# A change to a kernel

A Trainium2 kernel in raw Bass for eight cores. Each change is traced through the code before it is run; then its result is given, and at the end why.

## The inputs

From the reference program:

~~~python
kernel_name = 'mk_sandwich_d1_jaxref_2048_b9e46c'
def setup_inputs(seed: int = 0):
    np.random.seed(seed)
    _w = jnp.asarray
    def _L0_attn_setup():
        import jax, jax.numpy as jnp
        import numpy as np
        B, N, E, H = (1, 4096, 2048, 16)
        D = E // H
        DEGREE = 4
        LN_EPS = 1e-05
        ROPE_BASE = 10000.0
        def rope_cos_sin(n, d):
            inv_freq = 1.0 / ROPE_BASE ** (jnp.arange(0, d, 2, dtype=jnp.float32) / d)
            t = jnp.arange(n, dtype=jnp.float32)[:, None] * inv_freq[None, :]
            return (jnp.cos(t), jnp.sin(t))
        def apply_rope(x, cos, sin):
            x1, x2 = jnp.split(x, 2, axis=-1)
            c = cos[None, :, None, :]
            s = sin[None, :, None, :]
            return jnp.concatenate([x1 * c - x2 * s, x1 * s + x2 * c], axis=-1)
        def layernorm(x, scale, bias, eps=LN_EPS):
            m = jnp.mean(x, axis=-1, keepdims=True)
            v = jnp.var(x, axis=-1, keepdims=True)
            return (x - m) * jax.lax.rsqrt(v + eps) * scale + bias
        def polynomial_attention(q, k, v, degree, is_causal):
            a = jnp.einsum('bhnd,bhmd->bhnm', q, k) ** degree
            if is_causal:
                a = jnp.tril(a)
            denom = jnp.sum(a, axis=-1, keepdims=True)
            return jnp.einsum('bhnm,bhmd->bhnd', a / denom, v)
        key = jax.random.key(seed)
        k0, k1, k2 = jax.random.split(key, 3)
        x = jax.random.normal(k0, (B, N, E), dtype=jnp.float32)
        w_qkv = jax.random.normal(k1, (E, 3 * E), dtype=jnp.float32) * (1.0 / np.sqrt(E))
        w_out = jax.random.normal(k2, (E, E), dtype=jnp.float32) * (1.0 / np.sqrt(E))
        ln_scale = jnp.ones((D,), dtype=jnp.float32)
        ln_bias = jnp.zeros((D,), dtype=jnp.float32)
        return {'x': x, 'w_qkv': w_qkv, 'w_out': w_out, 'ln_scale': ln_scale, 'ln_bias': ln_bias}
    _L0_attn_in = _L0_attn_setup()
    def _L0_ffn_setup():
        import jax, jax.numpy as jnp
        import numpy as np
        def binarize_weight(w):
            alpha = jnp.mean(jnp.abs(w), axis=tuple(range(1, w.ndim)), keepdims=True)
            bw = jnp.where(w >= 0, 1.0, -1.0) * alpha
            return jax.lax.stop_gradient(bw - w) + w
        key = jax.random.key(seed)
        k1, k2, k3 = jax.random.split(key, 3)
        in_features, out_features = (2048, 2048)
        x = jax.random.normal(k1, (8, 2048, in_features), dtype=jnp.float32)
        std = np.sqrt(2.0 / out_features).astype(np.float32)
        weight = jax.random.normal(k2, (out_features, in_features), dtype=jnp.float32) * std
        bias = jax.random.normal(k3, (out_features,), dtype=jnp.float32) * 0.01
        return {'x': x, 'weight': weight, 'bias': bias}
    _L0_ffn_in = _L0_ffn_setup()
    _d = {
        "L0_attn_x": _L0_attn_in["x"],
        "L0_attn_w_qkv": _L0_attn_in["w_qkv"],
        "L0_attn_w_out": _L0_attn_in["w_out"],
        "L0_attn_ln_scale": _L0_attn_in["ln_scale"],
        "L0_attn_ln_bias": _L0_attn_in["ln_bias"],
        "L0_ffn_weight": _L0_ffn_in["weight"],
        "L0_ffn_bias": _L0_ffn_in["bias"],
    }
    _x0 = _d["L0_attn_x"]
    _d["L0_attn_x"] = jax.random.normal(jax.random.fold_in(jax.random.key(seed), 1), (8, 2048, 2048), dtype=_x0.dtype)
    del _x0
    return _d
~~~

## The kernel

This version passes the check below. Parts that the changes do not touch are left out, as marked.

~~~python
import contextlib
import numpy as np
import ml_dtypes
import concourse.bass as bass
import concourse.mybir as mybir
from concourse.ap import AP
# ... lines 7 to 12 stand in the diff
N = 2048
E = 2048
H = 16
D = 128
MC = 16
KC = 16
# ... lines 19 to 24 stand in the diff
    t = np.arange(N, dtype=np.float32)[:, None] * inv[None, :]
    cos = np.cos(t).astype(np.float32)
    sin = np.sin(t).astype(np.float32)
# ... lines 28 to 38 left out
    def wait_ge(self, sem, value):
        if value > self.top.get(sem.name, 0):
            self.eng.wait_ge(sem, value)
            self.top[sem.name] = value
# ... lines 43 to 85 left out
def build_nc():
    nc = bass.Bass("TRN2", target_bir_lowering=False)
    xh = nc.dram_tensor("xb", [N, E], F32, kind="ExternalInput")
    wqkv = nc.dram_tensor("wqkv", [E, 3 * E], F32, kind="ExternalInput")
# ... lines 90 to 105 stand in the diff
            return TE(nc.semaphore(name))
# ... lines 107 to 116 stand in the diff
        with contextlib.ExitStack() as sA:
            TA = sA.enter_context
            CT = TA(nc.sbuf_tensor("CT", [128, MC * 128], BF16))
# ... lines 120 to 123 left out
            OUTH = [TA(nc.sbuf_tensor(f"OUTH{i}", [128, N], BF16)) for i in range(2)]
            AFM = [TA(nc.sbuf_tensor(f"AFM{i}", [128, N], BF16)) for i in range(2)]
# ... lines 126 to 132 stand in the diff
            T2 = [TA(nc.sbuf_tensor(f"T2{i}", [128, 256], F32)) for i in range(2)]
            SUMS = TA(nc.sbuf_tensor("SUMS", [128, 32], F32))
            SS = TA(nc.sbuf_tensor("SS", [128, 32], F32))
# ... lines 136 to 139 left out
            QN = TA(nc.sbuf_tensor("QN", [128, MC * 256], BF16))
            P4S = [TA(nc.sbuf_tensor(f"P4S{i}", [128, 128], F32)) for i in range(4)]
            QFM = [TA(nc.sbuf_tensor(f"QFM{i}", [128, N], BF16)) for i in range(2)]
# ... lines 143 to 186 stand in the diff
        d_w = [[sem(f"d_w{i}_{k}") for k in range(3)] for i in range(2)]
        d_qk = [sem(f"d_qk{k}") for k in range(2)]
# ... lines 189 to 241 stand in the diff
            v.tensor_scalar(S[:, b0 + 2:b0 + 3], S[:, b0:b0 + 1], cp(C_I2048), None,
                            AOT.mult, AOT.bypass).then_inc(stp, 1)
            v.tensor_scalar(S[:, b0 + 3:b0 + 4], S[:, b0 + 1:b0 + 2], cp(C_I2048), None,
                            AOT.mult, AOT.bypass).then_inc(stp, 1)
            w.wait_ge(stp, base + 1)
            v.tensor_tensor(S[:, b0 + 4:b0 + 5], S[:, b0 + 2:b0 + 3],
                            S[:, b0 + 2:b0 + 3], AOT.mult).then_inc(stp, 1)
            w.wait_ge(stp, base + 3)
            v.tensor_tensor(S[:, b0 + 4:b0 + 5], S[:, b0 + 3:b0 + 4],
                            S[:, b0 + 4:b0 + 5], AOT.subtract).then_inc(stp, 1)
            w.wait_ge(dev, nth + 1)
            v.reciprocal(S[:, b0 + 6:b0 + 7], S[:, b0 + 5:b0 + 6]).then_inc(stp, 1)
            w.wait_ge(stp, base + 5)
        def ln_root_s(w, s, S, b0, stp, base, dev):
            w.wait_ge(stp, base + 4)
            s.activation(S[:, b0 + 5:b0 + 6], S[:, b0 + 4:b0 + 5], ACTF.Sqrt,
                         bias=cp(C_EPS)).then_inc(dev, 1)
        def pv_unit_t(w, t, h, i, j):
            u = unit(h, i, j)
            par = h % 2
# ... lines 262 to 279 left out
        def tensor_program(t):
            w = Seen(t)
            for kind, h, a, b in steps():
                if kind == "qkv":
# ... lines 284 to 288 left out
                    for kc in range(KC):
                        mm = t.matmul(
# ... lines 291 to 295 left out
                elif kind == "s":
                    i, j = a, b
                    par, u = h % 2, unit(h, i, j)
# ... lines 299 to 306 left out
                        pv_unit_t(w, t, h, i, j - LAG)
                elif kind == "end":
# ... lines 309 to 343 stand in the diff
                             (C_I2048, 1.0 / 2048.0), (C_EPS, EPS),
                             (C_TWO, 2.0), (C_ONE, 1.0)]:
                v.memset(CP[:, col:col + 1], val).then_inc(consts, 1)
# ... lines 347 to 359 stand in the diff
                v.tensor_scalar(LNC[b][:], XB[b][:], XS[:, 2:3], XS[:, 6:7],
                                AOT.subtract, AOT.mult).then_inc(lnc, 1)
# ... lines 362 to 368 stand in the diff
                    m, n = a, h * 16 + a
                    b = m % 2
                    w.wait_ge(pq, n + 1)
                    v.tensor_tensor(T1[b][:], PQ[b][:, 0:256],
                                    AP(CT, m * 128, [[MC * 128, 128], [0, 2], [1, 128]]),
                                    AOT.mult).then_inc(t1s, 1)
# ... lines 375 to 419 left out
                elif kind == "end":
# ... lines 421 to 427 left out
                    w.wait_ge(d_at[par], 16 * (h // 2))
                    for sub in range(4):
                        blk = i * 4 + sub
                        bank, off = sub // 2, 256 * (sub % 2)
                        v.tensor_scalar(OUTH[par][:, blk * 128:(blk + 1) * 128],
                                        PV[bank][:, off:off + 128],
                                        RINV[par][:, blk:blk + 1], None,
                                        AOT.mult, AOT.bypass).then_inc(oh, 1)
                elif kind == "fwsign":
# ... lines 437 to 496 stand in the diff
            for c in range(MC):
                ln_root_s(w, s, XS, 0, xst, 7 * c + 2, xsd)
            w.wait_ge(d_gam, 16)
            w.wait_ge(d_bet, 16)
            for kind, h, a, bb in steps():
                par = h % 2
                if kind == "qkv":
                    m, n = a, h * 16 + a
                    w.wait_ge(hst, 5 * h)
                    for k in range(2):
# ... lines 507 to 510 left out
                        s.activation(P4S[col % 4][:], QR[:, o:o + 128], ACTF.Square,
                                     accum_out=SS[:, col:col + 1]).then_inc(sq, 1)
# ... lines 513 to 515 left out
                elif kind == "final":
                    for k, fm in ((0, QFM), (1, KFM)):
                        w.wait_ge(d_qk[k], 16 * (h + 1))
                        s.activation(fm[par][:], fm[par][:], ACTF.Identity, bias=BET[:],
                                     scale=GAM[:]).then_inc(qf, 1)
                elif kind == "s":
# ... lines 522 to 529 left out
                    s.activation(S4B[u % 6][:, 0:nj], S2B[u % 4][:, 0:nj],
                                 ACTF.Square).then_inc(s4, 1)
                elif kind == "end":
# ... lines 533 to 535 left out
                    s.activation(RINV[par][:, i * 4:i * 4 + 4], DEN[par][:, i * 4:i * 4 + 4],
                                 ACTF.Ln).then_inc(lnd, 1)
                    w.wait_ge(lnd, 4 * h + i + 1)
# ... lines 539 to 600 stand in the diff
                        ).then_inc(d_st, 16)
            g.dma_start(out=TRI[:], in_=trih.ap()).then_inc(d_tri, 16)
# ... lines 603 to 606 left out
            for kind, h, a, b in steps():
                par = h % 2
                if kind == "wload":
                    w.wait_ge(pq, 16 * (h - 1))
                    for k, off in enumerate((h * 128, E + h * 128, 2 * E + h * 128)):
                        g.dma_start(out=AP(WH[par], k * 128,
                                           [[KC * 384, 128], [384, 16], [1, 128]]),
                                    in_=AP(wqkv, off, [[3 * E, 128], [3 * E * 128, 16],
# ... lines 615 to 698 stand in the diff
                b = c % 2
                w.wait_ge(lnc, c + 1)
                y.dma_start_transpose(
                    AP(LNXT, c * 128, [[KC * N, 128], [N, 16], [1, 128]]),
                    AP(LNC[b], 0, [[E, 128], [128, 16], [1, 128]])).then_inc(d_xt[b], 16)
            for kind, h, a, b in steps():
                par = h % 2
                if kind == "final":
                    w.wait_ge(qn, 32 * (h + 1))
                    w.wait_ge(ps, 40 * (h - 1))
                    for k, fm in ((0, QFM), (1, KFM)):
                        y.dma_start_transpose(
                            AP(fm[par], 0, [[N, 128], [128, 16], [1, 128]]),
                            QN[:, k * N:(k + 1) * N]).then_inc(d_qk[k], 16)
                elif kind == "spill":
                    w.wait_ge(oh, 16 * (h + 1))
                    w.wait_ge(d_as[par], 16 * (h // 2))
                    y.dma_start_transpose(
# ... lines 717 to 759 stand in the diff
            tensor_program(t)
        @block.vector
# ... lines 762 to 774 left out
def kernel(L0_attn_x, L0_attn_w_qkv, L0_attn_w_out, L0_attn_ln_scale,
# ... lines 776 to 781 left out
    base = {
        "wqkv": np.ascontiguousarray(np.asarray(L0_attn_w_qkv, np.float32)),
# ... lines 784 to 790 stand in the diff
    in_maps = [dict(base, xb=np.ascontiguousarray(x[b])) for b in range(8)]
    res = run_bass_kernel_spmd(nc, in_maps, core_ids=list(range(8)))
    return np.stack([np.asarray(res.results[b]["out"], np.float32)
                     for b in range(8)], axis=0)
~~~

## The check

Each version is built for the chip and then run in the instruction-level simulator with its race detector on. The run must end, and the outputs must be finite and agree with the reference within bounds. A version can fail by a data race, a semaphore race, a deadlock, NaN or inf, wrong values, a read of memory that it has not written, or a refusal by the build. The simulator fills memory that was never written with NaN and refuses most reads of bytes that still belong to an earlier tile.

## Change 1, to the kernel above

~~~diff
--- before.py
+++ after.py
@@ -7,6 +7,7 @@
 from concourse.bass_utils import run_bass_kernel_spmd
 F32 = mybir.dt.float32
 BF16 = mybir.dt.bfloat16
+FP8 = mybir.dt.float8e4
 AOT = mybir.AluOpType
 ACTF = mybir.ActivationFunctionType
 AX = mybir.AxisListType
@@ -19,6 +20,7 @@
 NB = 4
 EPS = 1e-5
 LAG = 4
+BLAG = 2
 SHIFT = 3
 def host_consts():
     inv = 1.0 / (10000.0 ** (np.arange(0, D, 2, dtype=np.float32) / D))
@@ -90,16 +92,14 @@
     wout = nc.dram_tensor("wout", [E, E], F32, kind="ExternalInput")
     gam = nc.dram_tensor("gam", [D], F32, kind="ExternalInput")
     bet = nc.dram_tensor("bet", [D], F32, kind="ExternalInput")
-    fw = nc.dram_tensor("fw", [E, E], F32, kind="ExternalInput")
+    fwt = nc.dram_tensor("fwt", [E, E], F32, kind="ExternalInput")
     fb = nc.dram_tensor("fb", [E], F32, kind="ExternalInput")
     ctabh = nc.dram_tensor("ctab", [N, D], BF16, kind="ExternalInput")
     stabh = nc.dram_tensor("stab", [N, D], BF16, kind="ExternalInput")
     trih = nc.dram_tensor("tri", [128, 128], BF16, kind="ExternalInput")
     out_h = nc.dram_tensor("out", [N, E], F32, kind="ExternalOutput")
-    attnt_h = nc.dram_tensor("attnt_sc", [E, N], BF16, kind="Internal")
-    out1_h = nc.dram_tensor("out1_sc", [N, E], F32, kind="Internal")
-    lnx2t_h = nc.dram_tensor("lnx2t_sc", [E, N], BF16, kind="Internal")
-    swt_h = nc.dram_tensor("swt_sc", [E, N], BF16, kind="Internal")
+    attn_h = nc.dram_tensor("attn_sc", [MC, 128, H, 128], BF16, kind="Internal")
+    sgn_h = nc.dram_tensor("sgn_sc", [E, E], FP8, kind="Internal")
     with contextlib.ExitStack() as top:
         TE = top.enter_context
         def sem(name):
@@ -107,10 +107,9 @@
         LNXT = TE(nc.sbuf_tensor("LNXT", [128, KC * N], BF16))
         GAM = TE(nc.sbuf_tensor("GAM", [128, 1], F32))
         BET = TE(nc.sbuf_tensor("BET", [128, 1], F32))
-        BIASF = TE(nc.sbuf_tensor("BIASF", [128, 16], F32))
         CP = TE(nc.sbuf_tensor("CP", [128, 8], F32))
-        ALPHA = TE(nc.sbuf_tensor("ALPHA", [128, 16], F32))
-        ALPHACC = TE(nc.sbuf_tensor("ALPHACC", [128, 16], F32))
+        ACC = TE(nc.sbuf_tensor("ACC", [128, E], F32))
+        ONE = TE(nc.sbuf_tensor("ONE", [128, 128], F32))
         C_ZERO, C_I128, C_I2048, C_EPS, C_TWO, C_ONE = 0, 1, 2, 3, 4, 5
         def cp(col):
             return CP[:, col:col + 1]
@@ -126,7 +125,6 @@
             XB = [TA(nc.sbuf_tensor(f"XB{i}", [128, E], F32)) for i in range(2)]
             LNC = [TA(nc.sbuf_tensor(f"LNC{i}", [128, E], BF16)) for i in range(2)]
             XS = TA(nc.sbuf_tensor("XS", [128, 8], F32))
-            SCR = TA(nc.sbuf_tensor("SCR", [128, E], BF16))
             WH = [TA(nc.sbuf_tensor(f"WH{i}", [128, KC * 384], BF16)) for i in range(2)]
             QR = TA(nc.sbuf_tensor("QR", [128, MC * 256], F32))
             T1 = [TA(nc.sbuf_tensor(f"T1{i}", [128, 256], F32)) for i in range(2)]
@@ -143,44 +141,40 @@
             KFM = [TA(nc.sbuf_tensor(f"KFM{i}", [128, N], BF16)) for i in range(2)]
             VPAD = [TA(nc.sbuf_tensor(f"VPAD{i}", [128, MC * 129], BF16))
                     for i in range(2)]
-            S2B = [TA(nc.sbuf_tensor(f"S2B{i}", [128, 512], BF16)) for i in range(4)]
             S4B = [TA(nc.sbuf_tensor(f"S4B{i}", [128, 512], BF16)) for i in range(6)]
             PQ = [TA(nc.psum_tensor(f"PQ{i}", [128, 512], F32)) for i in range(2)]
             PS = [TA(nc.psum_tensor(f"PS{i}", [128, 512], F32)) for i in range(4)]
             PV = [TA(nc.psum_tensor(f"PV{i}", [128, 512], F32)) for i in range(2)]
             XB0B = XB[0].bitcast(BF16)
             XB1B = XB[1].bitcast(BF16)
+            S2B = [XB1B[:, i * 512:(i + 1) * 512] for i in range(4)]
+            XB0E = XB[0].bitcast(FP8)
+            XB0U = XB[0].bitcast(mybir.dt.uint16)
+            XB1U = XB[1].bitcast(mybir.dt.uint16)
         with contextlib.ExitStack() as sB:
             TB = sB.enter_context
-            ATK = [TB(nc.sbuf_tensor(f"ATK{i}", [128, KC * 512], BF16))
-                   for i in range(2)]
-            XB2 = [TB(nc.sbuf_tensor(f"XB2{i}", [128, E], F32)) for i in range(4)]
-            APJT = [TB(nc.sbuf_tensor(f"APJT{i}", [128, 512], BF16))
-                    for i in range(4)]
-            APJ = [TB(nc.sbuf_tensor(f"APJ{i}", [128, 4 * E], BF16))
-                   for i in range(2)]
-            SCB = TB(nc.sbuf_tensor("SCB", [128, E], BF16))
-            O1 = [TB(nc.sbuf_tensor(f"O1{i}", [128, E], F32)) for i in range(2)]
-            LN2C = [TB(nc.sbuf_tensor(f"LN2C{i}", [128, E], BF16))
-                    for i in range(2)]
-            L2F = [TB(nc.sbuf_tensor(f"L2F{i}", [128, KC * 128], BF16))
-                   for i in range(2)]
-            BS = TB(nc.sbuf_tensor("BS", [128, 32], F32))
-            PB = [TB(nc.psum_tensor(f"PB{i}", [128, 512], F32)) for i in range(4)]
-        with contextlib.ExitStack() as sC:
-            TC = sC.enter_context
-            LX = [TC(nc.sbuf_tensor(f"LX{i}", [128, KC * 512], BF16))
-                  for i in range(2)]
-            YTT = [TC(nc.sbuf_tensor(f"YTT{i}", [128, 512], BF16))
-                   for i in range(4)]
-            YTM = [TC(nc.sbuf_tensor(f"YTM{i}", [128, 4 * E], BF16))
-                   for i in range(2)]
-            O1R = [TC(nc.sbuf_tensor(f"O1R{i}", [128, E], F32)) for i in range(4)]
-            OC = [TC(nc.sbuf_tensor(f"OC{i}", [128, E], F32)) for i in range(2)]
-            SCC = TC(nc.sbuf_tensor("SCC", [128, E], BF16))
-            CS = TC(nc.sbuf_tensor("CS", [128, 32], F32))
-            PC = [TC(nc.psum_tensor(f"PC{i}", [128, 512], F32)) for i in range(4)]
+            SW = TB(nc.sbuf_tensor("SW", [128, KC * E], FP8))
+            X = [TB(nc.sbuf_tensor(f"X{i}", [128, E], F32)) for i in range(5)]
+            Y = TB(nc.sbuf_tensor("Y", [128, E], F32))
+            ALPHB = TB(nc.sbuf_tensor("ALPHB", [128, E], F32))
+            JUNK = TB(nc.sbuf_tensor("JUNK", [128, E], BF16))
+            LN2C = [TB(nc.sbuf_tensor(f"LN2C{i}", [128, E], BF16)) for i in range(2)]
+            L2F = [TB(nc.sbuf_tensor(f"L2F{i}", [128, E], BF16)) for i in range(3)]
+            AT = [TB(nc.sbuf_tensor(f"AT{i}", [128, H * 128], BF16)) for i in range(3)]
+            BST = TB(nc.sbuf_tensor("BST", [128, 24], F32))
+            OST = TB(nc.sbuf_tensor("OST", [128, 24], F32))
+            BM = [TB(nc.sbuf_tensor(f"BM{i}", [128, 8], F32)) for i in range(5)]
+            OM = [TB(nc.sbuf_tensor(f"OM{i}", [128, 8], F32)) for i in range(2)]
+            CM = [TB(nc.sbuf_tensor(f"CM{i}", [128, 8], F32)) for i in range(2)]
+            PB = TB(nc.psum_tensor("PB", [128, E], F32))
+            PC = TB(nc.psum_tensor("PC", [128, E], F32))
         d_gam, d_bet, d_bias = sem("d_gam"), sem("d_bet"), sem("d_bias")
+        d_sw = sem("d_sw")
+        d_wo = [sem(f"d_wo{i}") for i in range(4)]
+        d_ar = [sem(f"d_ar{i}") for i in range(3)]
+        d_xr = [sem(f"d_xr{i}") for i in range(5)]
+        d_l2 = [sem(f"d_l2{i}") for i in range(3)]
+        d_out = [sem(f"d_out{i}") for i in range(5)]
         d_ct, d_st, d_tri = sem("d_ct"), sem("d_st"), sem("d_tri")
         d_x = [sem(f"d_x{i}") for i in range(2)]
         d_xt = [sem(f"d_xt{i}") for i in range(2)]
@@ -189,53 +183,35 @@
         d_at = [sem(f"d_at{i}") for i in range(2)]
         d_as = [sem(f"d_as{i}") for i in range(2)]
         d_fw = [sem(f"d_fw{i}") for i in range(2)]
-        d_ft, d_fs = sem("d_ft"), sem("d_fs")
-        d_wo, d_sw = sem("d_wo"), sem("d_sw")
-        d_atk = [sem(f"d_atk{i}") for i in range(2)]
-        d_xb2 = [sem(f"d_xb2{i}") for i in range(4)]
-        d_pjt = [sem(f"d_pjt{i}") for i in range(4)]
-        d_o1 = [sem(f"d_o1{i}") for i in range(2)]
-        d_l2t = [sem(f"d_l2t{i}") for i in range(2)]
-        d_l2s = [sem(f"d_l2s{i}") for i in range(2)]
-        d_lx = [sem(f"d_lx{i}") for i in range(2)]
-        d_o1r = [sem(f"d_o1r{i}") for i in range(4)]
-        d_yt = [sem(f"d_yt{i}") for i in range(4)]
-        d_out = [sem(f"d_out{i}") for i in range(2)]
+        d_fs = [sem(f"d_fs{i}") for i in range(2)]
         consts, ones = sem("consts"), sem("ones")
         xst, xsd, lnc = sem("xst"), sem("xsd"), sem("lnc")
         pq, t1s, t2s, vp, qr = sem("pq"), sem("t1s"), sem("t2s"), sem("vp"), sem("qr")
         sq, hst, hsd, qn, qf = sem("sq"), sem("hst"), sem("hsd"), sem("qn"), sem("qf")
         ps, s2, s4, tri, pvd = sem("ps"), sem("s2"), sem("s4"), sem("tri"), sem("pvd")
         den, lnd, rin, oh = sem("den"), sem("lnd"), sem("rin"), sem("oh")
-        sg, alr, ala, alf = sem("sg"), sem("alr"), sem("ala"), sem("alf")
-        pb, apt, bsum, bst, bsd = sem("pb"), sem("apt"), sem("bsum"), sem("bst"), sem("bsd")
-        o1w, o1x, l2c = sem("o1w"), sem("o1x"), sem("l2c")
-        pc, ytt, csum, cst, csd = sem("pc"), sem("ytt"), sem("csum"), sem("cst"), sem("csd")
-        ocw, ocx = sem("ocw"), sem("ocx")
+        sg, absd, ala = sem("sg"), sem("absd"), sem("ala")
+        pal, alb = sem("pal"), sem("alb")
+        pb, pc = sem("pb"), sem("pc")
+        bst, bag, bsd, brc, bnm = sem("bst"), sem("bag"), sem("bsd"), sem("brc"), sem("bnm")
+        o1, ost, oag, osd, orc, l2c = (sem("o1"), sem("ost"), sem("oag"), sem("osd"),
+                                       sem("orc"), sem("l2c"))
+        mul, yb, ysq, cst, csd, xsh, fin = (sem("mul"), sem("yb"), sem("ysq"), sem("cst"),
+                                            sem("csd"), sem("xsh"), sem("fin"))
         def stage_a_over(w):
             w.wait_ge(pvd, 640)
             w.wait_ge(oh, 256)
             w.wait_ge(ala, 16)
             w.wait_ge(d_as[0], 128)
             w.wait_ge(d_as[1], 128)
-            w.wait_ge(d_fs, 256)
-        def stage_b_over(w):
-            w.wait_ge(pb, 64)
-            w.wait_ge(l2c, 16)
-            w.wait_ge(d_l2s[0], 128)
-            w.wait_ge(d_l2s[1], 128)
-            w.wait_ge(d_o1[0], 128)
-            w.wait_ge(d_o1[1], 128)
-        def b_steps():
-            for tb in range(4):
-                yield ("load", tb, 0)
-                for s_ in range(16):
-                    yield ("mm", tb, s_)
-                    if tb >= 1 and s_ % 4 == 3:
-                        yield ("rows", tb - 1, s_ // 4)
-                        yield ("next", tb, s_ // 4)
-            for cl in range(4):
-                yield ("rows", 3, cl)
+            w.wait_ge(d_fs[0], 128)
+            w.wait_ge(d_fs[1], 128)
+        def row_steps():
+            for c in range(MC + BLAG):
+                if c < MC:
+                    yield ("proj", c)
+                if c >= BLAG:
+                    yield ("ffn", c - BLAG)
         def ln_smalls_v(w, v, S, b0, stp, base, dev, nth, ready):
             for s, value in ready:
                 w.wait_ge(s, value)
@@ -309,35 +285,42 @@
                     for j in range(max(0, b - LAG), b):
                         pv_unit_t(w, t, h, a, j)
             stage_a_over(w)
-            w.wait_ge(d_wo, 16)
-            for kind, tb, s_ in b_steps():
-                if kind == "mm":
-                    n = tb * 16 + s_
-                    w.wait_ge(d_atk[tb % 2], 16 * (tb // 2 + 1))
-                    w.wait_ge(apt, n - 3)
-                    for kc in range(KC):
-                        mm = t.matmul(
-                            PB[n % 4][:],
-                            LNXT[:, kc * N + s_ * 128:kc * N + s_ * 128 + 128],
-                            ATK[tb % 2][:, kc * 512:(kc + 1) * 512],
-                            start=(kc == 0), stop=(kc == KC - 1))
-                    mm.then_inc(pb, 1)
-            stage_b_over(w)
-            w.wait_ge(d_sw, 16)
-            for kind, tb, s_ in b_steps():
-                if kind == "mm":
-                    n = tb * 16 + s_
-                    w.wait_ge(d_lx[tb % 2], 16 * (tb // 2 + 1))
-                    w.wait_ge(ytt, n - 3)
-                    for kc in range(KC):
-                        mm = t.matmul(
-                            PC[n % 4][:],
-                            LNXT[:, kc * N + s_ * 128:kc * N + s_ * 128 + 128],
-                            LX[tb % 2][:, kc * 512:(kc + 1) * 512],
-                            start=(kc == 0), stop=(kc == KC - 1))
-                    mm.then_inc(pc, 1)
+            for nb in range(4):
+                mm = t.matmul(PC[:, nb * 512:(nb + 1) * 512], ONE[:],
+                              ACC[:, nb * 512:(nb + 1) * 512], start=True, stop=True)
+            mm.then_inc(pal, 1)
+            for kind, c in row_steps():
+                if kind == "proj":
+                    w.wait_ge(d_ar[c % 3], 16 * (c // 3 + 1))
+                    w.wait_ge(o1, c)
+                    for nb in range(4):
+                        w.wait_ge(d_wo[nb], 16)
+                        for kc in range(KC):
+                            mm = t.matmul(
+                                PB[:, nb * 512:(nb + 1) * 512],
+                                AT[c % 3][:, kc * 128:(kc + 1) * 128],
+                                LNXT[:, kc * N + nb * 512:kc * N + (nb + 1) * 512],
+                                start=(kc == 0), stop=(kc == KC - 1))
+                        mm.then_inc(pb, 1)
+                else:
+                    w.wait_ge(d_l2[c % 3], 16 * (c // 3 + 1))
+                    w.wait_ge(alb, 1)
+                    w.wait_ge(d_sw, 16)
+                    for nb in range(4):
+                        w.wait_ge(mul, 4 * (c - 1) + nb + 1)
+                        for kc in range(KC):
+                            mm = t.matmul(
+                                PC[:, nb * 512:(nb + 1) * 512],
+                                L2F[c % 3][:, kc * 128:(kc + 1) * 128],
+                                SW[:, kc * E + nb * 512:kc * E + (nb + 1) * 512],
+                                start=(kc == 0), stop=(kc == KC - 1))
+                        mm.then_inc(pc, 1)
         def wc_plane(kc):
             return XB0B[:, 0:E] if kc % 2 == 0 else XB1B[:, E:2 * E]
+        def bits_plane(kc):
+            return XB0U[:, 0:E] if kc % 2 == 0 else XB1U[:, E:2 * E]
+        def sg_plane(kc):
+            return XB0E[:, 2 * E + (kc % 2) * E:2 * E + (kc % 2 + 1) * E]
         def vector_program(v):
             w = Seen(v)
             for col, val in [(C_ZERO, 0.0), (C_I128, 1.0 / 128.0),
@@ -347,13 +330,14 @@
             for i in range(2):
                 v.memset(AP(VPAD[i], 128, [[MC * 129, 128], [129, 16], [1, 1]]),
                          1.0).then_inc(ones, 1)
-            v.memset(ALPHACC[:], 0.0).then_inc(ones, 1)
+            v.memset(ACC[:], 0.0).then_inc(ones, 1)
+            v.memset(ONE[:], 1.0).then_inc(ones, 1)
             w.wait_ge(consts, 6)
             for c in range(MC):
                 b = c % 2
                 w.wait_ge(d_x[b], 16 * (c // 2 + 1))
                 v.tensor_reduce(XS[:, 0:1], XB[b][:], AX.X, AOT.add).then_inc(xst, 1)
-                v.scalar_tensor_tensor(SCR[:], XB[b][:], cp(C_ZERO), XB[b][:], AOT.add,
+                v.scalar_tensor_tensor(QN[:, 0:E], XB[b][:], cp(C_ZERO), XB[b][:], AOT.add,
                                        AOT.mult, accum_out=XS[:, 1:2]).then_inc(xst, 1)
                 ln_smalls_v(w, v, XS, 0, xst, 7 * c + 2, xsd, c, [(xst, 7 * c + 2)])
                 w.wait_ge(d_xt[b], 16 * (c // 2))
@@ -362,7 +346,7 @@
             w.wait_ge(d_ct, 16)
             w.wait_ge(d_st, 16)
             w.wait_ge(d_tri, 16)
-            w.wait_ge(ones, 3)
+            w.wait_ge(ones, 4)
             for kind, h, a, bb in steps():
                 par = h % 2
                 if kind == "qkv":
@@ -437,60 +421,87 @@
                     kc = h
                     wpl = wc_plane(kc)
                     w.wait_ge(d_fw[kc % 2], 16 * (kc // 2 + 1))
-                    w.wait_ge(d_ft, 16 * kc)
-                    v.tensor_scalar(XB1B[:, 0:E], wpl, cp(C_ZERO), None, AOT.is_ge,
-                                    AOT.bypass).then_inc(sg, 1)
-                    w.wait_ge(sg, 2 * kc + 1)
-                    v.tensor_scalar(XB1B[:, 0:E], XB1B[:, 0:E], cp(C_TWO), cp(C_ONE),
-                                    AOT.mult, AOT.subtract).then_inc(sg, 1)
-                    v.tensor_reduce(ALPHA[:], AP(wpl.tensor, wpl.offset,
-                                                 [[2 * E, 128], [128, 16], [1, 128]]),
-                                    AX.X, AOT.add,
-                                    apply_absolute_value=True).then_inc(alr, 1)
-                    w.wait_ge(alr, kc + 1)
+                    w.wait_ge(d_fs[kc % 2], 16 * (kc // 2))
+                    v.tensor_scalar(sg_plane(kc), wpl, 0.0, 0.5, AOT.is_ge, AOT.subtract,
+                                    saturate=False).then_inc(sg, 1)
+                    w.wait_ge(sg, kc + 1)
+                    v.tensor_scalar(bits_plane(kc), bits_plane(kc), 0x7FFF, None,
+                                    AOT.bitwise_and, AOT.bypass).then_inc(absd, 1)
+                    w.wait_ge(absd, kc + 1)
                     w.wait_ge(ala, kc)
-                    v.tensor_tensor(ALPHACC[:], ALPHACC[:], ALPHA[:],
-                                    AOT.add).then_inc(ala, 1)
-            w.wait_ge(ala, 16)
-            v.tensor_scalar(ALPHA[:], ALPHACC[:], cp(C_I2048), None, AOT.mult,
-                            AOT.bypass).then_inc(alf, 1)
+                    v.tensor_tensor(ACC[:], wpl, ACC[:], AOT.add).then_inc(ala, 1)
             stage_a_over(w)
-            for kind, tb, cl in b_steps():
-                if kind != "rows":
-                    continue
-                tbb, c, b0 = tb % 2, tb * 4 + cl, cl * 8
-                cb = c % 2
-                ln_smalls_v(w, v, BS, b0, bst, 10 * c, bsd, 2 * c, [(bsum, 3 * c + 2)])
-                w.wait_ge(d_o1[cb], 16 * (c // 2))
-                v.tensor_scalar(O1[cb][:], APJ[tbb][:, cl * E:(cl + 1) * E],
-                                BS[:, b0 + 2:b0 + 3], BS[:, b0 + 6:b0 + 7],
-                                AOT.subtract, AOT.mult).then_inc(o1w, 1)
-                w.wait_ge(o1w, c + 1)
-                w.wait_ge(d_xb2[c % 4], 16 * (c // 4 + 1))
-                v.scalar_tensor_tensor(O1[cb][:], O1[cb][:], cp(C_ZERO), XB2[c % 4][:],
-                                       AOT.add, AOT.add,
-                                       accum_out=BS[:, b0:b0 + 1]).then_inc(o1x, 1)
-                ln_smalls_v(w, v, BS, b0, bst, 10 * c + 5, bsd, 2 * c + 1,
-                            [(o1x, c + 1), (bsum, 3 * c + 3)])
-                w.wait_ge(d_l2t[cb], 16 * (c // 2))
-                v.tensor_scalar(LN2C[cb][:], O1[cb][:], BS[:, b0 + 2:b0 + 3],
-                                BS[:, b0 + 6:b0 + 7], AOT.subtract,
-                                AOT.mult).then_inc(l2c, 1)
-            stage_b_over(w)
-            for kind, tb, cl in b_steps():
-                if kind != "rows":
-                    continue
-                tbb, c, b0 = tb % 2, tb * 4 + cl, cl * 8
-                cb = c % 2
-                ln_smalls_v(w, v, CS, b0, cst, 5 * c, csd, c, [(csum, 2 * c + 2)])
-                w.wait_ge(d_out[cb], 16 * (c // 2))
-                v.tensor_scalar(OC[cb][:], YTM[tbb][:, cl * E:(cl + 1) * E],
-                                CS[:, b0 + 2:b0 + 3], CS[:, b0 + 6:b0 + 7],
-                                AOT.subtract, AOT.mult).then_inc(ocw, 1)
-                w.wait_ge(ocw, c + 1)
-                w.wait_ge(d_o1r[c % 4], 16 * (c // 4 + 1))
-                v.tensor_tensor(OC[cb][:], OC[cb][:], O1R[c % 4][:],
-                                AOT.add).then_inc(ocx, 1)
+            w.wait_ge(pal, 1)
+            v.tensor_scalar(ALPHB[:], PC[:], 2.0 / 2048.0, None, AOT.mult,
+                            AOT.bypass).then_inc(alb, 1)
+            w.wait_ge(alb, 1)
+            for kind, c in row_steps():
+                if kind == "proj":
+                    bm, om, x = BM[c % 5], OM[c % 2], X[c % 5]
+                    for nb in range(4):
+                        w.wait_ge(pb, 4 * c + nb + 1)
+                        w.wait_ge(bag, c)
+                        v.bn_stats(BST[:, nb * 6:nb * 6 + 6],
+                                   PB[:, nb * 512:(nb + 1) * 512]).then_inc(bst, 1)
+                    w.wait_ge(bst, 4 * (c + 1))
+                    w.wait_ge(xsh, c - 4)
+                    v.bn_aggr(bm[:, 0:2], BST[:]).then_inc(bag, 1)
+                    w.wait_ge(bsd, c + 1)
+                    v.reciprocal(bm[:, 3:4], bm[:, 2:3]).then_inc(brc, 1)
+                    w.wait_ge(brc, c + 1)
+                    w.wait_ge(d_xr[c % 5], 16 * (c // 5 + 1))
+                    v.scalar_tensor_tensor(x[:], PB[:], bm[:, 3:4], x[:], AOT.mult,
+                                           AOT.add).then_inc(o1, 1)
+                    v.tensor_scalar(bm[:, 4:5], bm[:, 0:1], bm[:, 3:4], -1.0, AOT.mult,
+                                    AOT.mult).then_inc(bnm, 1)
+                    w.wait_ge(o1, c + 1)
+                    w.wait_ge(oag, c)
+                    for nb in range(4):
+                        v.bn_stats(OST[:, nb * 6:nb * 6 + 6],
+                                   x[:, nb * 512:(nb + 1) * 512]).then_inc(ost, 1)
+                    w.wait_ge(ost, 4 * (c + 1))
+                    v.bn_aggr(om[:, 0:2], OST[:]).then_inc(oag, 1)
+                    w.wait_ge(osd, c + 1)
+                    v.reciprocal(om[:, 3:4], om[:, 2:3]).then_inc(orc, 1)
+                    w.wait_ge(orc, c + 1)
+                    w.wait_ge(d_l2[(c - 2) % 3], 16 * ((c - 2) // 3 + 1))
+                    v.tensor_scalar(LN2C[c % 2][:], x[:], om[:, 0:1], om[:, 3:4],
+                                    AOT.subtract, AOT.mult).then_inc(l2c, 1)
+                else:
+                    bm, cm, x = BM[c % 5], CM[c % 2], X[c % 5]
+                    w.wait_ge(d_bias, 16)
+                    for nb in range(4):
+                        w.wait_ge(pc, 4 * c + nb + 1)
+                        w.wait_ge(fin, c)
+                        v.tensor_tensor(Y[:, nb * 512:(nb + 1) * 512],
+                                        PC[:, nb * 512:(nb + 1) * 512],
+                                        ALPHB[:, nb * 512:(nb + 1) * 512],
+                                        AOT.mult).then_inc(mul, 1)
+                    w.wait_ge(mul, 4 * (c + 1))
+                    v.scalar_tensor_tensor(Y[:], Y[:], 0.0, ACC[:], AOT.add, AOT.add,
+                                           accum_out=cm[:, 0:1]).then_inc(yb, 1)
+                    w.wait_ge(yb, c + 1)
+                    v.tensor_scalar(cm[:, 4:5], cm[:, 0:1], 1.0 / 2048.0, None, AOT.mult,
+                                    AOT.bypass).then_inc(cst, 1)
+                    w.wait_ge(cst, 6 * c + 1)
+                    v.tensor_tensor(cm[:, 5:6], cm[:, 4:5], cm[:, 4:5],
+                                    AOT.mult).then_inc(cst, 1)
+                    w.wait_ge(cst, 6 * c + 2)
+                    w.wait_ge(ysq, c + 1)
+                    v.scalar_tensor_tensor(cm[:, 2:3], cm[:, 1:2], 1.0 / 2048.0, cm[:, 5:6],
+                                           AOT.mult, AOT.subtract).then_inc(cst, 1)
+                    w.wait_ge(csd, c + 1)
+                    v.reciprocal(cm[:, 3:4], cm[:, 6:7]).then_inc(cst, 1)
+                    w.wait_ge(cst, 6 * c + 4)
+                    v.tensor_scalar(cm[:, 5:6], cm[:, 4:5], cm[:, 3:4], -1.0, AOT.mult,
+                                    AOT.mult).then_inc(cst, 1)
+                    w.wait_ge(cst, 6 * c + 5)
+                    w.wait_ge(bnm, c + 1)
+                    v.tensor_tensor(cm[:, 7:8], cm[:, 5:6], bm[:, 4:5],
+                                    AOT.add).then_inc(cst, 1)
+                    w.wait_ge(xsh, c + 1)
+                    v.scalar_tensor_tensor(x[:], Y[:], cm[:, 3:4], x[:], AOT.mult,
+                                           AOT.add).then_inc(fin, 1)
         def scalar_program(s):
             w = Seen(s)
             w.wait_ge(consts, 6)
@@ -539,62 +550,33 @@
                     s.activation(RINV[par][:, i * 4:i * 4 + 4], RINV[par][:, i * 4:i * 4 + 4],
                                  ACTF.Exp, scale=-1.0).then_inc(rin, 1)
             stage_a_over(w)
-            for kind, tb, q in b_steps():
-                tbb = tb % 2
-                if kind == "mm":
-                    n = tb * 16 + q
-                    w.wait_ge(pb, n + 1)
-                    w.wait_ge(d_pjt[n % 4], 16 * (n // 4))
-                    s.activation(APJT[n % 4][:], PB[n % 4][:], ACTF.Identity).then_inc(apt, 1)
-                elif kind == "rows":
-                    cl, c, b0 = q, tb * 4 + q, q * 8
-                    for k in range(4):
-                        w.wait_ge(d_pjt[k], 16 * 4 * (tb + 1))
-                    w.wait_ge(l2c, c - 3)
-                    w.wait_ge(bsum, 3 * c)
-                    s.activation(SCB[:], APJ[tbb][:, cl * E:(cl + 1) * E], ACTF.Identity,
-                                 accum_out=BS[:, b0:b0 + 1]).then_inc(bsum, 1)
-                    w.wait_ge(bsum, 3 * c + 1)
-                    s.activation(SCB[:], APJ[tbb][:, cl * E:(cl + 1) * E], ACTF.Square,
-                                 accum_out=BS[:, b0 + 1:b0 + 2]).then_inc(bsum, 1)
-                    ln_root_s(w, s, BS, b0, bst, 10 * c, bsd)
-                    w.wait_ge(o1x, c + 1)
-                    w.wait_ge(bsum, 3 * c + 2)
-                    s.activation(SCB[:], O1[c % 2][:], ACTF.Square,
-                                 accum_out=BS[:, b0 + 1:b0 + 2]).then_inc(bsum, 1)
-                    ln_root_s(w, s, BS, b0, bst, 10 * c + 5, bsd)
-            stage_b_over(w)
-            w.wait_ge(alf, 1)
-            w.wait_ge(d_bias, 16)
-            for kind, tb, q in b_steps():
-                tbb = tb % 2
-                if kind == "mm":
-                    n, s_ = tb * 16 + q, q
-                    w.wait_ge(pc, n + 1)
-                    w.wait_ge(d_yt[n % 4], 16 * (n // 4))
-                    s.activation(YTT[n % 4][:], PC[n % 4][:], ACTF.Identity,
-                                 bias=BIASF[:, s_:s_ + 1],
-                                 scale=ALPHA[:, s_:s_ + 1]).then_inc(ytt, 1)
-                elif kind == "rows":
-                    cl, c, b0 = q, tb * 4 + q, q * 8
-                    for k in range(4):
-                        w.wait_ge(d_yt[k], 16 * 4 * (tb + 1))
-                    w.wait_ge(ocw, c - 3)
-                    w.wait_ge(csum, 2 * c)
-                    s.activation(SCC[:], YTM[tbb][:, cl * E:(cl + 1) * E], ACTF.Identity,
-                                 accum_out=CS[:, b0:b0 + 1]).then_inc(csum, 1)
-                    w.wait_ge(csum, 2 * c + 1)
-                    s.activation(SCC[:], YTM[tbb][:, cl * E:(cl + 1) * E], ACTF.Square,
-                                 accum_out=CS[:, b0 + 1:b0 + 2]).then_inc(csum, 1)
-                    ln_root_s(w, s, CS, b0, cst, 5 * c, csd)
+            for kind, c in row_steps():
+                if kind == "proj":
+                    bm, om = BM[c % 5], OM[c % 2]
+                    w.wait_ge(bag, c + 1)
+                    s.activation(bm[:, 2:3], bm[:, 1:2], ACTF.Sqrt,
+                                 bias=cp(C_EPS)).then_inc(bsd, 1)
+                    w.wait_ge(oag, c + 1)
+                    s.activation(om[:, 2:3], om[:, 1:2], ACTF.Sqrt,
+                                 bias=cp(C_EPS)).then_inc(osd, 1)
+                else:
+                    cm, x = CM[c % 2], X[c % 5]
+                    w.wait_ge(yb, c + 1)
+                    w.wait_ge(ysq, c)
+                    s.activation(JUNK[:], Y[:], ACTF.Square,
+                                 accum_out=cm[:, 1:2]).then_inc(ysq, 1)
+                    w.wait_ge(cst, 6 * c + 3)
+                    s.activation(cm[:, 6:7], cm[:, 2:3], ACTF.Sqrt,
+                                 bias=cp(C_EPS)).then_inc(csd, 1)
+                    w.wait_ge(cst, 6 * c + 6)
+                    s.activation(x[:], x[:], ACTF.Identity,
+                                 bias=cm[:, 7:8]).then_inc(xsh, 1)
         def gpsimd_program(g):
             w = Seen(g)
             g.dma_start(out=GAM[:], in_=AP(gam, 0, [[1, 128], [1, 1]]),
                         allow_slow_non_contiguous=True).then_inc(d_gam, 16)
             g.dma_start(out=BET[:], in_=AP(bet, 0, [[1, 128], [1, 1]]),
                         allow_slow_non_contiguous=True).then_inc(d_bet, 16)
-            g.dma_start(out=BIASF[:], in_=AP(fb, 0, [[1, 128], [128, 16]]),
-                        allow_slow_non_contiguous=True).then_inc(d_bias, 16)
             g.dma_start(out=CT[:], in_=AP(ctabh, 0, [[128, 128], [128 * 128, 16], [1, 128]])
                         ).then_inc(d_ct, 16)
             g.dma_start(out=ST[:], in_=AP(stabh, 0, [[128, 128], [128 * 128, 16], [1, 128]])
@@ -615,84 +597,57 @@
                                                        [1, 128]])).then_inc(d_w[par][k], 16)
                 elif kind == "spill":
                     w.wait_ge(d_at[par], 16 * (h // 2 + 1))
-                    g.dma_start(out=attnt_h[h * 128:(h + 1) * 128, :],
-                                in_=AFM[par][:]).then_inc(d_as[par], 16)
+                    g.dma_start(out=AP(attn_h, h * 128,
+                                       [[H * 128, 128], [128 * H * 128, 16], [1, 128]]),
+                                in_=AP(AFM[par], 0, [[N, 128], [128, 16], [1, 128]])
+                                ).then_inc(d_as[par], 16)
                 elif kind == "fwload":
                     kc = h
                     w.wait_ge(lnc, 16)
                     w.wait_ge(ala, kc - 1)
                     g.dma_start(out=wc_plane(kc),
-                                in_=AP(fw, kc * 128, [[E, 128], [E * 128, 16], [1, 128]])
+                                in_=fwt[kc * 128:(kc + 1) * 128, :]
                                 ).then_inc(d_fw[kc % 2], 16)
                 elif kind == "fwsign":
                     kc = h
-                    w.wait_ge(d_ft, 16 * (kc + 1))
-                    g.dma_start(out=swt_h[kc * 128:(kc + 1) * 128, :],
-                                in_=XB0B[:, E:2 * E]).then_inc(d_fs, 16)
+                    w.wait_ge(sg, kc + 1)
+                    g.dma_start(out=sgn_h[kc * 128:(kc + 1) * 128, :],
+                                in_=sg_plane(kc)).then_inc(d_fs[kc % 2], 16)
                 elif kind == "wout":
                     w.wait_ge(pq, 256)
-                    g.dma_start(out=AP(LNXT, 0, [[KC * N, 128], [N, 16], [1, N]]),
-                                in_=AP(wout, 0, [[E, 128], [E * 128, 16], [1, E]])
-                                ).then_inc(d_wo, 16)
+                    for nb in range(4):
+                        g.dma_start(out=AP(LNXT, nb * 512, [[KC * N, 128], [N, 16], [1, 512]]),
+                                    in_=AP(wout, nb * 512, [[E, 128], [E * 128, 16], [1, 512]])
+                                    ).then_inc(d_wo[nb], 16)
             stage_a_over(w)
-            for c in range(4):
-                g.dma_start(out=XB2[c][:], in_=xh[c * 128:(c + 1) * 128, :]
-                            ).then_inc(d_xb2[c], 16)
-            for kind, tb, q in b_steps():
-                if kind == "load":
-                    if tb == 0:
-                        g.dma_start(out=ATK[0][:],
-                                    in_=AP(attnt_h, 0, [[N, 128], [N * 128, 16], [1, 512]])
-                                    ).then_inc(d_atk[0], 16)
-                    if tb < 3:
-                        nt = tb + 1
-                        w.wait_ge(pb, 16 * (nt - 1))
-                        g.dma_start(out=ATK[nt % 2][:],
-                                    in_=AP(attnt_h, nt * 512,
-                                           [[N, 128], [N * 128, 16], [1, 512]])
-                                    ).then_inc(d_atk[nt % 2], 16)
-                elif kind == "rows":
-                    c = tb * 4 + q
-                    cb = c % 2
-                    w.wait_ge(o1x, c + 1)
-                    g.dma_start(out=out1_h[c * 128:(c + 1) * 128, :], in_=O1[cb][:]
-                                ).then_inc(d_o1[cb], 16)
-                    w.wait_ge(d_l2t[cb], 16 * (c // 2 + 1))
-                    g.dma_start(out=AP(lnx2t_h, c * 128, [[N, 128], [N * 128, 16], [1, 128]]),
-                                in_=L2F[cb][:]).then_inc(d_l2s[cb], 16)
-                elif kind == "next":
-                    c = tb * 4 + q
-                    w.wait_ge(o1x, c - 3)
-                    g.dma_start(out=XB2[c % 4][:], in_=xh[c * 128:(c + 1) * 128, :]
-                                ).then_inc(d_xb2[c % 4], 16)
-            stage_b_over(w)
-            g.dma_start(out=AP(LNXT, 0, [[KC * N, 128], [N, 16], [1, N]]),
-                        in_=AP(swt_h, 0, [[N, 128], [N * 128, 16], [1, N]])
+            for c in range(3):
+                g.dma_start(out=AT[c][:], in_=AP(attn_h, c * 128 * H * 128,
+                                                 [[H * 128, 128], [1, H * 128]])
+                            ).then_inc(d_ar[c], 16)
+                g.dma_start(out=X[c][:], in_=xh[c * 128:(c + 1) * 128, :]
+                            ).then_inc(d_xr[c], 16)
+            g.dma_start(out=AP(SW, 0, [[KC * E, 128], [E, 16], [1, E]]),
+                        in_=AP(sgn_h, 0, [[E, 128], [E * 128, 16], [1, E]])
                         ).then_inc(d_sw, 16)
-            g.dma_start(out=LX[0][:], in_=AP(lnx2t_h, 0, [[N, 128], [N * 128, 16], [1, 512]])
-                        ).then_inc(d_lx[0], 16)
-            for c in range(4):
-                g.dma_start(out=O1R[c][:], in_=out1_h[c * 128:(c + 1) * 128, :]
-                            ).then_inc(d_o1r[c], 16)
-            for kind, tb, q in b_steps():
-                if kind == "load" and tb < 3:
-                    nt = tb + 1
-                    w.wait_ge(pc, 16 * (nt - 1))
-                    g.dma_start(out=LX[nt % 2][:],
-                                in_=AP(lnx2t_h, nt * 512, [[N, 128], [N * 128, 16], [1, 512]])
-                                ).then_inc(d_lx[nt % 2], 16)
-                elif kind == "rows":
-                    c = tb * 4 + q
-                    w.wait_ge(ocx, c + 1)
-                    g.dma_start(out=out_h[c * 128:(c + 1) * 128, :], in_=OC[c % 2][:]
-                                ).then_inc(d_out[c % 2], 16)
-                elif kind == "next":
-                    c = tb * 4 + q
-                    w.wait_ge(ocx, c - 3)
-                    g.dma_start(out=O1R[c % 4][:], in_=out1_h[c * 128:(c + 1) * 128, :]
-                                ).then_inc(d_o1r[c % 4], 16)
-            w.wait_ge(d_out[0], 128)
-            w.wait_ge(d_out[1], 128)
+            w.wait_ge(pal, 1)
+            g.dma_start(out=ACC[:], in_=AP(fb, 0, [[0, 128], [1, E]])).then_inc(d_bias, 16)
+            for kind, c in row_steps():
+                if kind == "proj":
+                    if c + 3 < MC:
+                        n = c + 3
+                        w.wait_ge(pb, 4 * (c + 1))
+                        g.dma_start(out=AT[n % 3][:], in_=AP(attn_h, n * 128 * H * 128,
+                                                             [[H * 128, 128], [1, H * 128]])
+                                    ).then_inc(d_ar[n % 3], 16)
+                        w.wait_ge(d_out[n % 5], 16 * (n // 5))
+                        g.dma_start(out=X[n % 5][:], in_=xh[n * 128:(n + 1) * 128, :]
+                                    ).then_inc(d_xr[n % 5], 16)
+                else:
+                    w.wait_ge(fin, c + 1)
+                    g.dma_start(out=out_h[c * 128:(c + 1) * 128, :], in_=X[c % 5][:]
+                                ).then_inc(d_out[c % 5], 16)
+            for k in range(5):
+                w.wait_ge(d_out[k], 16 * len(range(k, MC, 5)))
         def sync_program(y):
             w = Seen(y)
             for c in range(MC):
@@ -717,43 +672,14 @@
                         AP(AFM[par], 0, [[N, 128], [128, 16], [1, 128]]),
                         AP(OUTH[par], 0, [[N, 128], [128, 16], [1, 128]])
                     ).then_inc(d_at[par], 16)
-                elif kind == "fwsign":
-                    kc = h
-                    w.wait_ge(sg, 2 * kc + 2)
-                    w.wait_ge(d_fs, 16 * kc)
-                    y.dma_start_transpose(
-                        AP(XB0B, E, [[2 * E, 128], [128, 16], [1, 128]]),
-                        XB1B[:, 0:E]).then_inc(d_ft, 16)
             stage_a_over(w)
-            for kind, tb, q in b_steps():
-                tbb = tb % 2
-                if kind == "mm":
-                    n = tb * 16 + q
-                    w.wait_ge(apt, n + 1)
-                    w.wait_ge(o1w, 4 * (tb - 1))
-                    y.dma_start_transpose(
-                        AP(APJ[tbb], q * 128, [[4 * E, 128], [E, 4], [1, 128]]),
-                        AP(APJT[n % 4], 0, [[512, 128], [128, 4], [1, 128]])
-                    ).then_inc(d_pjt[n % 4], 16)
-                elif kind == "rows":
-                    c = tb * 4 + q
-                    cb = c % 2
-                    w.wait_ge(l2c, c + 1)
-                    w.wait_ge(d_l2s[cb], 16 * (c // 2))
-                    y.dma_start_transpose(
-                        AP(L2F[cb], 0, [[KC * 128, 128], [128, 16], [1, 128]]),
-                        AP(LN2C[cb], 0, [[E, 128], [128, 16], [1, 128]])
-                    ).then_inc(d_l2t[cb], 16)
-            stage_b_over(w)
-            for kind, tb, q in b_steps():
-                if kind == "mm":
-                    n = tb * 16 + q
-                    w.wait_ge(ytt, n + 1)
-                    w.wait_ge(ocw, 4 * (tb - 1))
-                    y.dma_start_transpose(
-                        AP(YTM[tb % 2], q * 128, [[4 * E, 128], [E, 4], [1, 128]]),
-                        AP(YTT[n % 4], 0, [[512, 128], [128, 4], [1, 128]])
-                    ).then_inc(d_yt[n % 4], 16)
+            for c in range(MC):
+                w.wait_ge(l2c, c + 1)
+                w.wait_ge(pc, 4 * (c - 2))
+                y.dma_start_transpose(
+                    AP(L2F[c % 3], 0, [[KC * 128, 128], [128, 16], [1, 128]]),
+                    AP(LN2C[c % 2], 0, [[E, 128], [128, 16], [1, 128]])
+                ).then_inc(d_l2[c % 3], 16)
         block = TE(nc.Block())
         @block.tensor
         def _(t):
@@ -784,7 +710,7 @@
         "wout": np.ascontiguousarray(np.asarray(L0_attn_w_out, np.float32)),
         "gam": np.ascontiguousarray(np.asarray(L0_attn_ln_scale, np.float32)),
         "bet": np.ascontiguousarray(np.asarray(L0_attn_ln_bias, np.float32)),
-        "fw": np.ascontiguousarray(np.asarray(L0_ffn_weight, np.float32)),
+        "fwt": np.ascontiguousarray(np.asarray(L0_ffn_weight, np.float32).T),
         "fb": np.ascontiguousarray(np.asarray(L0_ffn_bias, np.float32)),
         "ctab": consts["ctab"], "stab": consts["stab"], "tri": consts["tri"],
     }
~~~

### Trace

1. Hunks in order.
- Names: `FP8`, `BLAG = 2`.
- DRAM: `fwt` (host-transposed) replaces `fw`; `attn_sc` [16,128,16,128] and `sgn_sc` fp8 replace four scratch tensors.
- Top SBUF: `ACC` and `ONE` come in; `BIASF`, `ALPHA`, `ALPHACC` go.
- Stage A: `SCR` goes (scratch is now `QN[:, 0:E]`). `S2B` becomes views of `XB1B`; fp8 and uint16 views of `XB` are added.
- Old stages B and C become one stage: `SW`, `X`x5, `Y`, `ALPHB`, `JUNK`, `LN2C`x2, `L2F`x3, `AT`x3, stats, `PB` and `PC` of four banks each.
- Semaphores are renamed; `stage_a_over` waits on two `d_fs`; `row_steps` replaces `b_steps`.
- All five engine programs are rewritten for the tail; the fw path loses its transpose.

2. Is there space? Stage A gains 8192+512 (`ACC`, `ONE`) and loses 192+4096+4096, net +320 bytes. The printed stage A items sum to about 209800 bytes, against roughly 208 KiB = 212992. The left-out lines hold further tensors, so the total cannot be formed. Stage B: 65536 + 8192+512+40 + 32768 + 40960 + 8192+8192+4096 + 8192 + 12288 + 12288 + about 480 = 201736. That fits. PSUM is 2+4+2 banks in A and 4+4 in B, which is 8 each time.

3. Do the aliases inside `XB` overlap? `XB` has 8192 bytes per partition. `wc_plane(0)` is XB0 bytes 0-4095, and the two `sg_plane`s are 4096-6143 and 6144-8191. `wc_plane(1)` is XB1 4096-8191; `S2B` is XB1 0-4095, four of 1024 bytes. They are disjoint. `fwload` waits `lnc` 16, so LN reads of `XB` are over.

4. The weight path for kc=0, 1, 2 and 15. The load at kc=2 waits `ala` 1, meaning kc=0's add into `ACC` has finished with plane 0. `sg_plane(2)` waits `d_fs[0]` 16, the store of kc=0. The store waits `sg` kc+1. The in-place AND waits `sg` kc+1 and the add waits `absd` kc+1. At kc=15 the counts are `ala` 16 and `d_fs` 128 each, which is what `stage_a_over` asks. Values: is_ge minus 0.5 gives ±0.5, and `ALPHB` uses 2/2048, so the product is sign times mean |w|. Whether `saturate=False` and a bf16-by-fp8 matmul are accepted by the builder the Trainium skill does not say; nothing printed refuses them.

5. `ones` reaches 4 with VPAD twice, `ACC` and `ONE`; vector waits `ones` 4 before it adds into `ACC`. TensorE reads both after `ala` 16, which follows that wait in vector order. `ACC` is refilled with the bias after `pal` 1, and `pal` sits on the last of four matmuls. The Trainium skill's tensor engine page says matmuls start and end in program order, so the bank-0 matmul is covered. `fb` is read by `Y` after `d_bias` 16.

6. Layouts. The spill writes `attn_h[mc, d, h, tok]`; `AT[c]` reads partition d, free h*128+tok; so `AT[:, kc*128:...]` is head kc with tokens as columns, paired with `wout` row kc*128+p in `LNXT`. `SW` partition p, block kc is input row kc*128+p, which matches the transposed `L2F`. Both agree.

7. PSUM order. Projection c waits `o1` c, set by the vector's last read of `PB` for row c-1. FFN block nb waits `mul` 4(c-1)+nb+1, the vector read of that bank for the row before; at c=0 `alb` 1 covers the alpha read. No two engines meet in a bank.

8. Vector and scalar, first trips. For c=0, `d_l2[(c-2)%3]` has target 16*((-2)//3+1) = 0, so no wait; c=1 also 0; c=2 waits `d_l2[0]` 16, the transpose of row 0. `Y` is rewritten only after `fin` c, which follows `xsh` and so `ysq`. `BM` slot c%5 is guarded by `xsh` c-4. These counts hold.

9. The gpsimd tail by hand. Before the loop it loads `AT[0..2]` and `X[0..2]`. `row_steps` yields proj 0, proj 1, proj 2, ffn 0, proj 3, ffn 1, and so on, since `c >= BLAG` is tested after the proj yield.
- proj 0: n=3; `pb` 4; `d_out[3]` target 16*(3//5)=0, no wait; loads `X[3]`.
- proj 1: n=4; `pb` 8; target 0; loads `X[4]`.
- proj 2: n=5; `pb` 12; `w.wait_ge(d_out[n % 5], 16 * (n // 5))` is `d_out[0]` ≥ 16.

10. Who raises `d_out[0]`? Only `g.dma_start(out=out_h[...], in_=X[c % 5][:]).then_inc(d_out[c % 5], 16)`, and row 0's is in step ffn 0. That step is gpsimd's next one, behind the wait of proj 2. Could `Seen` skip it? It issues any value above the recorded one; 16 exceeds 0. Could another engine store row 0? Sync only transposes after stage A, and no other printed line increments `d_out`. So gpsimd waits for an increment that it alone issues afterwards.

11. What follows elsewhere: `AT[2]` for row 5 was already issued before the wait, so the others run on for a few rows. `X[0]` of row 5 never comes, so vector stops at `d_xr[0]` 32 for proj 5, and no output row is ever stored. The stall occurs on every schedule; five `X` buffers with a prefetch of three and a lag of two need row 0's store issued before the load of row 5.

12. Weighing. The gpsimd self-wait at proj 2 is certain on any timing. The only thing that could come earlier is a builder refusal over the fp8 operands or the nearly full stage A, which no printed line supports. No race was found in the rows before the stall. The forecast is a deadlock: gpsimd stuck at `d_out[0]` ≥ 16 before issuing the store of row 0.

Verdict before the run: it deadlocks (chance of passing: 3 in 100).

### Result

The version deadlocked.

~~~text
DeadlockException: Deadlock detected!
simulate(): machine quiescent with 5 timeline(s) still parked — deadlock:
  Core 0: PL waits for an instruction of its own.
  Core 0: PL is stuck at I-21839 (EventSemaphore, just before kernel.py:643): d_out0 (Sem119) is 0 and must be >= 16. PL I-21842 (DMACopy, kernel.py:647) would add 16, but comes 3 instructions after this wait, on the same engine; 3 more instructions would add to it.
  Core 0: PE is stuck at I-9573 (EventSemaphore, just before kernel.py:299): d_ar0 (Sem108) is 32 and must be >= 48. PL I-21844 (DMACopy, kernel.py:639) would add 16, but comes 5 instructions after I-21839, where PL is stuck; 3 more instructions would add to it.
  Core 0: ACT is stuck at I-21483 (EventSemaphore, just before kernel.py:560): oag (Sem185) is 5 and must be >= 6. DVE I-15633 (BNStatsAggregate, kernel.py:463) would add 1, but comes 10 instructions after I-15623, where DVE is stuck; 10 more instructions would add to it.
  Core 0: SP is stuck at I-22078 (EventSemaphore, just before kernel.py:679): l2c (Sem188) is 5 and must be >= 6. DVE I-15638 (TensorScalarPtr, kernel.py:468) would add 1, but comes 15 instructions after I-15623, where DVE is stuck; 10 more instructions would add to it.
  Core 0: DVE is stuck at I-15623 (EventSemaphore, just before kernel.py:453): d_xr0 (Sem111) is 16 and must be >= 32. PL I-21840 (DMACopy, kernel.py:643) would add 16, but comes 1 instruction after I-21839, where PL is stuck; 2 more instructions would add to it.
~~~

## Trying a fix

Step 10 found it: PL parks on `d_out0` ≥ 16 at 0, and its own store of row 0 comes 3 instructions later. DVE's `d_xr0` at 16 follows. A repair that keeps the store and the load on gpsimd and stores from `X` itself must issue row c's store before the wait that lets row c+5 into `X[c % 5]`.

~~~diff
--- before.py
+++ after.py
@@ -640,11 +640,16 @@
                                                              [[H * 128, 128], [1, H * 128]])
                                     ).then_inc(d_ar[n % 3], 16)
-                        w.wait_ge(d_out[n % 5], 16 * (n // 5))
-                        g.dma_start(out=X[n % 5][:], in_=xh[n * 128:(n + 1) * 128, :]
-                                    ).then_inc(d_xr[n % 5], 16)
+                        if n < 5:
+                            g.dma_start(out=X[n][:], in_=xh[n * 128:(n + 1) * 128, :]
+                                        ).then_inc(d_xr[n], 16)
                 else:
                     w.wait_ge(fin, c + 1)
                     g.dma_start(out=out_h[c * 128:(c + 1) * 128, :], in_=X[c % 5][:]
                                 ).then_inc(d_out[c % 5], 16)
+                    if c + 5 < MC:
+                        n = c + 5
+                        w.wait_ge(d_out[n % 5], 16 * (n // 5))
+                        g.dma_start(out=X[n % 5][:], in_=xh[n * 128:(n + 1) * 128, :]
+                                    ).then_inc(d_xr[n % 5], 16)
             for k in range(5):
                 w.wait_ge(d_out[k], 16 * len(range(k, MC, 5)))
~~~

Rows 3 and 4 still load in proj 0 and 1; rows 5 to 15 load in ffn 0 to 10, each behind its slot's completed store. Every row loads once, so the `d_xr` and final `d_out` totals stay. Row 5 needs only `fin` 1, which DVE reaches in ffn 0, before proj 5. No memory is added. The remaining risk is a fault the stall hid: reuse of `BM` and `X` from row 5, or a final value out of bounds. Chance of passing: 88 in 100.

The patched version passed the check.

The run confirms that the stall is gone, that the check finds no fault behind it, and that the outputs hold; nothing was run on a chip. The patch cures the fault and keeps all of the change. In it gpsimd waits for the completed store of row c before it issues the next `AT` load. The forecast says "Row 5 needs only `fin` 1", but its load also waits for `d_out[0]` ≥ 16, the completed store.

## Why change 1 failed

An engine issues in program order, so a wait whose only possible increment stands later on that same engine is never met. The rule comes from the code and the message. Before the change the reload of `O1R` on gpsimd waited for `ocx` c-3, which vector raises, and the stores left from the separate `OC` buffers, whose `d_out` vector waited for.

A chip would hang too: the Trainium skill's page on debugging hangs names unsatisfiable semaphore waits as a cause.

The trace in hindsight. The forecast was right, and by the reported cause. Steps 9 and 10 decided it.

Step 11 holds as well: "`AT[2]` for row 5 was already issued before the wait, so the others run on for a few rows" is true of row 5, and PE indeed stops one row later, at `d_ar0` 48 for row 6. A slip was found in a sum of step 2, and the verdict does not rest on it.

The failing run got through stage A and, on vector, rows 0 to 4 of the projection, and the patched version passed, so the builder's acceptance of `saturate=False`, the fp8 operand and the space, left open in steps 2 and 4, is settled for build and simulator. Step 2 calls about 209800 bytes the sum of the printed stage A items, but the printed declarations come to 205704; the other 4096 likely belong to `ST`, which is loaded like `CT` and whose declaration is left out.

To carry over. When a prefetch on one queue waits for the completion of a buffer's store issued on the same queue, list that queue's steps in order and check, given buffer count, prefetch distance and consumer lag, that every store a wait counts is issued before that wait, starting with the first wait that has a nonzero target.
